# A change to a kernel

A Trainium2 kernel in raw Bass. Each change is traced through the code before it is run; then its result is given, and at the end why.

## The inputs

From the reference program:

~~~python
kernel_name = 'mk_macaron_d1_jaxref_r4_fb0402'
_drawn_inputs = setup_inputs
def setup_inputs(seed: int=0):
    np.random.seed(seed)
    _w = jnp.asarray
    def _L0_attn_setup():
        import jax, jax.numpy as jnp
        import numpy as np
        DIM_EMB = 256
        NUM_HEADS = 16
        DIM_HEAD = DIM_EMB // NUM_HEADS
        key = jax.random.key(seed)
        k1, k2, k3 = jax.random.split(key, 3)
        x = jax.random.normal(k1, (4, 512, DIM_EMB), dtype=jnp.float32)
        w_qkv = jax.random.normal(k2, (3 * NUM_HEADS * DIM_HEAD, DIM_EMB), dtype=jnp.float32) * DIM_EMB ** (-0.5)
        w_out = jax.random.normal(k3, (DIM_EMB, NUM_HEADS * DIM_HEAD), dtype=jnp.float32) * (NUM_HEADS * DIM_HEAD) ** (-0.5)
        return {'x': x, 'w_qkv': w_qkv, 'w_out': w_out}
    _L0_attn_in = _L0_attn_setup()
    def _L0_ffn_setup():
        import jax, jax.numpy as jnp
        import numpy as np
        BLOCK = 16
        _GRID = jnp.array([0.0, 0.5, 1.0, 1.5, 2.0, 3.0, 4.0, 6.0], dtype=jnp.float32)
        _MID = jnp.array([0.25, 0.75, 1.25, 1.75, 2.5, 3.5, 5.0], dtype=jnp.float32)
        def fp4_quant_dequant(x):
            shape = x.shape
            xb = x.reshape(shape[:-1] + (shape[-1] // BLOCK, BLOCK))
            scale = jnp.max(jnp.abs(xb), axis=-1, keepdims=True) / 6.0
            scale = jnp.maximum(scale, jnp.float32(1e-12))
            xn = xb / scale
            idx = jnp.searchsorted(_MID, jnp.abs(xn))
            q = _GRID[idx] * jnp.sign(xn) * scale
            return q.reshape(shape)
        def fp4_linear(x, w):
            xq = fp4_quant_dequant(x)
            wq = fp4_quant_dequant(w)
            return jnp.einsum('bsk,nk->bsn', xq, wq)
        key = jax.random.key(seed)
        k1, k2, k3, k4 = jax.random.split(key, 4)
        H, I = (256, 704)
        x = jax.random.normal(k1, (4, 1024, H), dtype=jnp.float32)
        w_gate = jax.random.normal(k2, (I, H), dtype=jnp.float32) * 0.02
        w_up = jax.random.normal(k3, (I, H), dtype=jnp.float32) * 0.02
        w_down = jax.random.normal(k4, (H, I), dtype=jnp.float32) * 0.02
        return {'x': x, 'w_gate': w_gate, 'w_up': w_up, 'w_down': w_down}
    _L0_ffn_in = _L0_ffn_setup()
    _d = {'L0_attn_x': _L0_attn_in['x'], 'L0_attn_w_qkv': _L0_attn_in['w_qkv'], 'L0_attn_w_out': _L0_attn_in['w_out'], 'L0_ffn_w_gate': _L0_ffn_in['w_gate'], 'L0_ffn_w_up': _L0_ffn_in['w_up'], 'L0_ffn_w_down': _L0_ffn_in['w_down']}
    _x0 = _d['L0_attn_x']
    _d['L0_attn_x'] = jax.random.normal(jax.random.fold_in(jax.random.key(seed), 1), (4, 2048, 256), dtype=_x0.dtype)
    del _x0
    return _d
def setup_inputs(seed=0):
    import zlib
    import numpy as np
    out = dict(_drawn_inputs(seed))
    spreads = {}
    factors = {}
    for name, (base, spread) in spreads.items():
        noise = np.random.default_rng([zlib.crc32(name.encode()), seed]).standard_normal(out[name].shape)
        drawn = base * np.exp(spread * noise) if base else spread * noise
        out[name] = jnp.asarray(drawn.astype(out[name].dtype))
    for name, factor in factors.items():
        out[name] = (out[name] * factor).astype(out[name].dtype)
    return out
~~~

## The kernel

This version passes the check below. Parts that the changes do not touch are left out, as marked.

~~~python
from contextlib import ExitStack
import numpy as np
import concourse.bass as bass
from concourse import mybir
ALU = mybir.AluOpType
ACT = mybir.ActivationFunctionType
AX = mybir.AxisListType
F32 = mybir.dt.float32
BF16 = mybir.dt.bfloat16
I32 = mybir.dt.int32
P = 128
D = 256
I = 704
H = 16
DH = 16
B, S = 4, 2048
KT = S // P
NT = B * KT
KD = D // P
FC = 6
BLK = 16
HW = I // 2
LAST = I - (FC - 1) * P
# ... lines 24 to 26 left out
SHRINK = 1.0 + 2.0**-22
TINY = 1e-12
def blocks_of(ap):
    return ap.rearrange("p (b k) -> p b k", k=BLK)
def spread(scale, width):
    return scale.unsqueeze(2).broadcast_to([P, width // BLK, BLK])
def staged(eng, step, n, back, ahead, unroll=2):
    lo = -(-(back + 2) // unroll) * unroll
    hi = lo + (n - ahead - lo) // unroll * unroll
    for i in range(-ahead, lo):
        step(i, i % unroll, lambda k, i=i: 0 <= i + k < n)
    with eng.Fori(lo, hi - unroll + 1, unroll) as i:
        for u in range(unroll):
            step(i + u, u, lambda k: True)
    for i in range(hi, n + back):
        step(i, i % unroll, lambda k, i=i: 0 <= i + k < n)
# ... lines 43 to 46 left out
PAIRS = 6 * DH
# ... lines 48 to 63 left out
def weights_phase(nc, m, x, w_qkv, w_out, w_gate, w_up, w_down):
    GU = 2 * I // P
    W1, W2 = GU * D, KD * I
    with ExitStack() as ctx:
        def sb(name, shape, dt=F32):
            return ctx.enter_context(nc.sbuf_tensor(name, shape, dt))
        def sem(name):
            return ctx.enter_context(nc.semaphore(name))
        raw = sb("w_raw", [P, W1 + W2])
        gu, dn = raw[:, 0:W1], raw[:, W1:W1 + W2]
        gu3 = gu.rearrange("p (r d) -> p r d", d=D)
        dn3 = dn.rearrange("p (r i) -> p r i", i=I)
        qkv_raw = sb("qkv_raw", [P, 6, D])
        out_raw = sb("out_raw", [P, KD, D])
# ... lines 78 to 81 left out
        ps = ctx.enter_context(nc.psum_tensor("w_ps", [P, 8, 512], F32))
        gate_loaded, ffn_loaded, proj_loaded = sem("gate_w_loaded"), sem("ffn_w_loaded"), sem("proj_w_loaded")
        half = I - (I // P) * P
        full = I // P
        x_loaded = [sem(f"x_loaded{b}") for b in range(B)]
        ident_zero, ident_ready = sem("ident_zero"), sem("ident_ready")
        dve_step = sem("w_dve_step")
        ROUNDERS = 8
        gu_quantised, dn_step = sem("gate_up_quantised"), sem("w_down_step")
        DN_STEPS = 3
        turned, kept = sem("w_turned"), sem("w_kept")
        jobs = []
        for k in range(KD):
# ... lines 95 to 98 left out
            jobs.append(([out_raw[:, j, k * P:(k + 1) * P] for j in range(KD)], m.w_outT[:, k, :], P))
        first_quantised = len(jobs)
        for k in range(KD):
# ... lines 102 to 106 left out
        for c in range(FC):
            rows = P if c < FC - 1 else LAST
            jobs.append(([dn3[:, j, c * P:c * P + rows] for j in range(KD)], m.w_dnT[0:rows, c, :], rows))
        with nc.Block() as block:
            @block.sync
            def _(sp):
                sp.dma_start(gu3[:, 0:full, :], w_gate[0:full * P, :].rearrange("(r p) d -> p r d", p=P)).then_inc(gate_loaded, 16)
                sp.dma_start(gu3[0:half, full, :], w_gate[full * P:I, :]).then_inc(ffn_loaded, 16)
                sp.dma_start(gu3[half:P, full, :], w_up[0:half, :]).then_inc(ffn_loaded, 16)
                sp.dma_start(gu3[:, full + 1:GU, :], w_up[half:I, :].rearrange("(r p) d -> p r d", p=P)).then_inc(ffn_loaded, 16)
# ... lines 117 to 122 left out
            def _(pool):
                nc.gpsimd.memset(m.ident[:], 0.0).then_inc(ident_zero, 1)
                nc.gpsimd.memset(m.ident_bf[:], 0.0).then_inc(ident_zero, 1)
                pool.wait_ge(ident_zero, 2)
                for t in (m.ident, m.ident_bf):
# ... lines 128 to 131 left out
                nc.gpsimd.tensor_tensor(s_dn, s_dn, r_dn, ALU.add).then_inc(dn_step, 1)
# ... lines 133 to 135 left out
                nc.gpsimd.tensor_tensor(blocks_of(dn), blocks_of(s_dn), spread(scale[:, W1 // BLK:], W2), ALU.mult).then_inc(dn_step, 1)
            @block.tensor
            def _(pe):
                pe.wait_ge(ident_ready, 2)
                pe.wait_ge(proj_loaded, 32)
                for j, (pieces, _, rows) in enumerate(jobs):
# ... lines 142 to 147 left out
                    for k, piece in enumerate(pieces):
                        last = nc.tensor.transpose(ps[0:rows, j % 8, k * P:(k + 1) * P], piece, m.ident[:])
                    last.then_inc(turned, 1)
            @block.scalar
            def _(act):
                for j, (pieces, to, rows) in enumerate(jobs):
                    act.wait_ge(turned, j + 1)
                    nc.scalar.copy(to, ps[0:rows, j % 8, 0:len(pieces) * P]).then_inc(kept, 1)
            @block.vector
            def _(dve):
                n = [0]
                def link(ins):
                    n[0] += 1
                    ins.then_inc(dve_step, 1)
# ... lines 162 to 167 stand in the diff
                dve.wait_ge(ffn_loaded, 64)
                link(nc.vector.tensor_reduce(amax[:, W0 // BLK:], blocks_of(raw[:, W0:]), AX.X, ALU.max, apply_absolute_value=True))
                nc.vector.tensor_scalar(scale[:], amax[:], 1.0 / 6.0, TINY, ALU.mult, ALU.max).then_inc(dve_step, 1)
                n[0] += 1
                link(nc.vector.tensor_scalar(inv[:], amax[:], SHRINK / 6.0, TINY, ALU.mult, ALU.max))
                link(nc.vector.reciprocal(inv[:], inv[:]))
                link(nc.vector.tensor_tensor(blocks_of(scaled), blocks_of(raw[:]), spread(inv[:], W), ALU.mult))
                link(nc.vector.tensor_scalar(rounder.bitcast(I32), scaled.bitcast(I32), EXPONENT, None, ALU.bitwise_and))
                link(nc.vector.tensor_scalar(rounder, rounder, 1.0, ROUNDER, ALU.max, ALU.mult))
                link(nc.vector.tensor_tensor(scaled[:, 0:W1], scaled[:, 0:W1], rounder[:, 0:W1], ALU.add))
                link(nc.vector.tensor_tensor(scaled[:, 0:W1], scaled[:, 0:W1], rounder[:, 0:W1], ALU.subtract))
                nc.vector.tensor_tensor(blocks_of(gu), blocks_of(scaled[:, 0:W1]), spread(scale[:, 0:W1 // BLK], W1), ALU.mult).then_inc(gu_quantised, 1)
                for b in range(B):
                    dve.wait_ge(x_loaded[b], 16)
                    for t in range(b * KT, (b + 1) * KT):
                        nc.vector.bn_stats(m.stats[:, t, :], m.x[:, t, :])
def norm_phase(nc, m, tag):
    with ExitStack() as ctx:
        def sb(name):
            return ctx.enter_context(nc.sbuf_tensor(f"{name}_{tag}", [P, NT], F32))
# ... lines 188 to 191 left out
        mean_e, m2_e, mean_o, m2_o = (m.stats[:, :, k] for k in (1, 2, 4, 5))
        with nc.Block() as block:
            @block.vector
            def _(dve):
# ... lines 196 to 200 left out
                link(nc.vector.tensor_tensor(mean[:], mean_e, mean_o, ALU.add))
                link(nc.vector.tensor_scalar(mean[:], mean[:], -0.5, None, ALU.mult))
                link(nc.vector.tensor_tensor(diff[:], mean_e, mean_o, ALU.subtract))
                link(nc.vector.tensor_tensor(diff[:], diff[:], diff[:], ALU.mult))
                link(nc.vector.tensor_tensor(var[:], m2_e, m2_o, ALU.add))
                link(nc.vector.scalar_tensor_tensor(out=var[:], in0=diff[:], scalar=D / 4.0, in1=var[:], op0=ALU.mult, op1=ALU.add))
                link(nc.vector.tensor_scalar(var[:], var[:], 1.0 / D, EPS, ALU.mult, ALU.add))
                dve.wait_ge(rooted, 1)
                link(nc.vector.reciprocal(m.rstd[:], root[:]))
                link(nc.vector.tensor_tensor(corr[:], var[:], m.rstd[:], ALU.mult))
                link(nc.vector.tensor_tensor(corr[:], corr[:], m.rstd[:], ALU.mult))
                link(nc.vector.tensor_scalar(corr[:], corr[:], -0.5, 1.5, ALU.mult, ALU.add))
                link(nc.vector.tensor_tensor(m.rstd[:], m.rstd[:], corr[:], ALU.mult))
                link(nc.vector.tensor_tensor(m.shift[:], mean[:], m.rstd[:], ALU.mult))
# ... lines 215 to 217 left out
                nc.scalar.activation(root[:], var[:], ACT.Sqrt).then_inc(rooted, 1)
def ffn_phase(nc, m, tag, out):
    with ExitStack() as ctx:
        def sb(name, shape, dt=F32):
            return ctx.enter_context(nc.sbuf_tensor(f"{name}_{tag}", shape, dt))
        def sem(name):
            return ctx.enter_context(nc.semaphore(f"{name}_{tag}"))
        def bank(name, shape):
            return ctx.enter_context(nc.psum_tensor(f"{name}_{tag}", shape, F32))
        XB, HB = D // BLK, I // BLK
        z, zs, zq = (sb(n, [P, 2, D]) for n in ("z", "z_scaled", "z_quant"))
        zM, zr = (sb(n, [P, D]) for n in ("z_rounder", "z_rounded"))
        zamax = sb("z_amax", [P, XB])
        zscale, zinv = (sb(n, [P, 2, XB]) for n in ("z_scale", "z_inv"))
# ... lines 232 to 252 stand in the diff
        H_STEPS = 8
        gate = ps_gu[:, 0:2, 0:HW]
# ... lines 255 to 260 stand in the diff
                def step(i, q, live):
                    if live(1):
                        act.wait_ge(zT_turned, i + 2)
# ... lines 264 to 275 stand in the diff
                        nc.scalar.activation(z[:, q, :], m.x[:, i + 4, :], ACT.Identity,
                                             bias=m.shift[:, bass.ds(i + 4, 1)], scale=m.rstd[:, bass.ds(i + 4, 1)]).then_inc(z_ready, 1)
                    if live(0):
                        act.wait_ge(gu_done, i + 1)
# ... lines 280 to 299 stand in the diff
                            dve.wait_ge(pool_z, (i + 2) * PZ_STEPS)
                        nc.vector.tensor_scalar(zscale[:, 1 - q, :], zamax[:], SHRINK / 6.0, TINY, ALU.mult, ALU.max).then_inc(z_step, 1)
                    if z3:
                        dve.wait_ge(z_step, (i + 3) * Z_STEPS + 2)
                        nc.vector.reciprocal(zinv[:, 1 - q, :], zscale[:, 1 - q, :]).then_inc(z_step, 1)
                    if here:
# ... lines 306 to 313 stand in the diff
                    if here:
                        link(2)
                        if live(-2):
                            dve.wait_ge(hq_ready, i - 1)
                        nc.vector.tensor_scalar(hscale[:, q, :], hamax[:], SHRINK / 6.0, TINY, ALU.mult, ALU.max).then_inc(h_step, 1)
                    if here:
                        link(3)
                        nc.vector.reciprocal(hinv[:], hscale[:, q, :]).then_inc(h_step, 1)
                    if here:
                        link(4)
                        nc.vector.tensor_tensor(blocks_of(hs[:, q, :]), blocks_of(h[:]), spread(hinv[:], I), ALU.mult).then_inc(h_step, 1)
                    if z3:
                        dve.wait_ge(z_scaled, i + 4)
                        if live(2):
                            dve.wait_ge(pool_z, (i + 2) * PZ_STEPS + 2)
                        nc.vector.tensor_scalar(zM[:].bitcast(I32), zs[:, 1 - q, :].bitcast(I32), EXPONENT, None, ALU.bitwise_and).then_inc(m_step, 1)
                    if here:
                        link(5)
                        nc.vector.tensor_scalar(hM[:, q, :].bitcast(I32), hs[:, q, :].bitcast(I32), EXPONENT, None, ALU.bitwise_and).then_inc(h_step, 1)
                    if z3:
                        dve.wait_ge(m_step, (i + 3) * M_STEPS + 1)
                        nc.vector.tensor_scalar(zM[:], zM[:], 1.0, ROUNDER, ALU.max, ALU.mult).then_inc(m_step, 1)
                    if here:
                        link(6)
                        nc.vector.tensor_scalar(hM[:, q, :], hM[:, q, :], 1.0, ROUNDER, ALU.max, ALU.mult).then_inc(h_step, 1)
# ... lines 339 to 345 stand in the diff
                    if live(3):
                        pool.wait_ge(z_step, (i + 4) * Z_STEPS)
                        nc.gpsimd.tensor_tensor(blocks_of(zs[:, 1 - q, :]), blocks_of(z[:, 1 - q, :]), spread(zinv[:, 1 - q, :], D), ALU.mult).then_inc(z_scaled, 1)
                        pool.wait_ge(m_step, (i + 4) * M_STEPS)
                        nc.gpsimd.tensor_tensor(zr[:], zs[:, 1 - q, :], zM[:], ALU.add).then_inc(pool_z, 1)
                        pool.wait_ge(pool_z, (i + 3) * PZ_STEPS + 1)
                        nc.gpsimd.tensor_tensor(zr[:], zr[:], zM[:], ALU.subtract).then_inc(pool_z, 1)
                        pool.wait_ge(pool_z, (i + 3) * PZ_STEPS + 2)
                        if live(1):
                            pool.wait_ge(zT_turned, i + 2)
                        nc.gpsimd.tensor_tensor(blocks_of(zq[:, 1 - q, :]), blocks_of(zr[:]), spread(zscale[:, 1 - q, :], D), ALU.mult).then_inc(pool_z, 1)
                    if live(0):
                        pool.wait_ge(h_step, (i + 1) * H_STEPS)
                        if live(-1):
                            pool.wait_ge(hq_ready, i)
                        nc.gpsimd.tensor_tensor(hr[:], hs[:, q, :], hM[:, q, :], ALU.subtract).then_inc(hr_ready, 1)
# ... lines 362 to 369 stand in the diff
                    pe.wait_ge(pool_z, (i + 2) * PZ_STEPS)
                    if live(0):
                        pe.wait_ge(zT_kept, i + 1)
                    for k in range(KD):
                        last = nc.tensor.transpose(ps_zT[:, k * P:(k + 1) * P], zq[:, 1 - q, k * P:(k + 1) * P], m.ident[:])
                    last.then_inc(zT_turned, 1)
                def step(i, q, live):
# ... lines 377 to 389 stand in the diff
                        if live(-1):
                            pe.wait_ge(h_step, (i - 1) * H_STEPS + 1)
                        for k in range(KD):
                            for c in range(4):
                                last = nc.tensor.matmul(ps_gu[:, c, 0:HW], zT[:, q, k * P:(k + 1) * P],
                                                        m.w_guT[:, k, c * HW:(c + 1) * HW], start=(k == 0), stop=(k == KD - 1))
# ... lines 396 to 411 stand in the diff
                    G = 4
                    result = out.rearrange("b (p k) d -> b p k d", k=KT)
                    with sp.Fori(0, B) as b:
                        for j in range(KT // G):
                            sp.wait_ge(x_done, b * KT + (j + 1) * G)
                            sp.dma_start(result[b, :, j * G:(j + 1) * G, :],
                                         m.x[:, bass.ds(b * KT + j * G, G), :]).then_inc(stored, 16)
                    sp.wait_ge(stored, 16 * NT // G)
def project_phase(nc, m):
    C = 4
    NC = NT // C
    W = C * P
    MAX_FROM = NC // 2
    DUOS = 2 * KT // (NC - MAX_FROM)
    with ExitStack() as ctx:
        def sb(name, shape, dt=F32):
            return ctx.enter_context(nc.sbuf_tensor(name, shape, dt))
        def sem(name):
            return ctx.enter_context(nc.semaphore(name))
        y = sb("y", [P, C, D])
        yT = sb("yT", [P, 2, KD, W])
        parts = sb("qk_parts", [P, 2, 3, 4, W], BF16)
        rest = sb("qk_rest", [P, 4, W])
        ps_T = ctx.enter_context(nc.psum_tensor("ps_yT", [P, KD, W], F32))
        ps_qk = ctx.enter_context(nc.psum_tensor("ps_qk", [P, 4, W], F32))
        ps_v = ctx.enter_context(nc.psum_tensor("ps_v", [P, C, D], F32))
        y_ready, y_turned, yT_kept = sem("y_ready"), sem("y_turned"), sem("yT_kept")
        qk_done, v_done, v_kept = sem("qk_done"), sem("v_done"), sem("v_kept")
        high, rested, middle, low = sem("high_part"), sem("rest_ready"), sem("middle_part"), sem("low_part")
        parts_stored = [sem("parts_stored0"), sem("parts_stored1")]
        STORES = 6
        duo_full, duo_used = sem("duo_full"), sem("duo_used")
        def chunks(eng, step):
            for i in range(-2, C):
                step(i, i % 2, lambda k, i=i: 0 <= i + k < NC, False)
            for lo, hi, maxima in ((C, MAX_FROM, False), (MAX_FROM, NC - 2, True)):
                with eng.Fori(lo, hi - 1, 2) as i:
                    for u in range(2):
                        step(i + u, u, lambda k: True, maxima)
            for i in range(NC - 2, NC + 2):
                step(i, i % 2, lambda k, i=i: 0 <= i + k < NC, i < NC)
        with nc.Block() as block:
            @block.scalar
            def _(act):
                def step(i, q, live, maxima):
                    if live(1):
                        act.wait_ge(y_turned, i + 2)
                        if live(-1):
                            act.wait_ge(v_done, i)
                        nc.scalar.copy(yT[:, 1 - q], ps_T[:]).then_inc(yT_kept, 1)
                    if live(-1):
                        act.wait_ge(rested, i)
                        nc.scalar.copy(parts[:, 1 - q, 1], rest[:]).then_inc(middle, 1)
                    if live(2):
                        if live(1):
                            act.wait_ge(y_turned, i + 2)
                        for j in range(C):
                            t = (i + 2) * C + j
                            last = nc.scalar.activation(y[:, j, :], m.x[:, t, :], ACT.Identity,
                                                        bias=m.shift[:, bass.ds(t, 1)], scale=m.rstd[:, bass.ds(t, 1)])
                        last.then_inc(y_ready, 1)
                    if live(0):
                        act.wait_ge(qk_done, i + 1)
                        if live(-2):
                            act.wait_ge(parts_stored[q], (i // 2) * (16 * STORES) if isinstance(i, int) else (i - q) * (8 * STORES))
                        nc.scalar.copy(parts[:, q, 0], ps_qk[:]).then_inc(high, 1)
                chunks(act, step)
            @block.tensor
            def _(pe):
                def duo(i, r, live):
# ... lines 482 to 487 left out
                    for e in range(2):
                        kb = 2 * (r % 2) + e
                        last = nc.tensor.matmul(ps_T[:, e, :], m.Q0[0:PAIRS, bass.ds((i - MAX_FROM) * (DUOS // 2 * P) + r // 2 * P, P)],
                                                m.K0[0:PAIRS, kb * W:(kb + 1) * W], start=True, stop=True)
                    last.then_inc(duo_full, 1)
                def step(i, q, live, maxima):
                    if live(1):
                        pe.wait_ge(y_ready, i + 2)
                        if live(0):
                            pe.wait_ge(yT_kept, i + 1)
                        for j in range(C):
                            for k in range(KD):
                                last = nc.tensor.transpose(ps_T[:, k, j * P:(j + 1) * P], y[:, j, k * P:(k + 1) * P], m.ident[:])
                        last.then_inc(y_turned, 1)
                    if live(0):
                        pe.wait_ge(yT_kept, i + 1)
                        if live(-1):
                            pe.wait_ge(rested, i)
                        for f in range(4):
                            for k in range(KD):
                                last = nc.tensor.matmul(ps_qk[:, f, :], m.w_qkvT[:, k, f * P:(f + 1) * P], yT[:, q, k, :],
                                                        start=(k == 0), stop=(k == KD - 1))
                            if f == 3:
                                last.then_inc(qk_done, 1)
                            if maxima:
                                duo(i, f, live)
                        if live(-1):
                            pe.wait_ge(v_kept, i)
                        for j in range(C):
                            for k in range(KD):
                                last = nc.tensor.matmul(ps_v[:, j, :], yT[:, q, k, j * P:(j + 1) * P], m.w_qkvT[:, k, 2 * D:3 * D],
                                                        start=(k == 0), stop=(k == KD - 1))
                        last.then_inc(v_done, 1)
                        if maxima:
                            pe.wait_ge(duo_used, (i - MAX_FROM) * DUOS + DUOS)
                chunks(pe, step)
            @block.vector
            def _(dve):
                v_at = m.va.rearrange("p (b h k d) -> p b k h d", b=B, h=H, d=DH)
                def body(b, maxima):
                    for cc in range(NC // B):
                        if maxima:
                            for r in range(DUOS):
# ... lines 531 to 533 left out
                                nc.vector.tensor_reduce(at, ps_T[:], AX.X, ALU.max).then_inc(duo_used, 1)
# ... lines 535 to 539 left out
                        for j in range(C):
                            last = nc.vector.tensor_copy(v_at[:, b, cc * C + j], ps_v[:, j].rearrange("p (h d) -> p h d", d=DH))
                        last.then_inc(v_kept, 1)
# ... lines 543 to 553 left out
            def _(sp):
                def store(b):
                    for cc in range(NC // B):
                        sp.wait_ge(low, b * (NC // B) + cc + 1)
                        for s in range(2):
                            for part in range(3):
                                rows = m.qk_parts[s, part].rearrange("(b f p) t -> b p f t", b=B, p=P)
                                sp.dma_start(rows[b, :, :, cc * W:(cc + 1) * W],
# ... lines 562 to 570 left out
def attend_phase(nc, m):
# ... lines 572 to 576 left out
    STRIP = 32
# ... lines 578 to 583 left out
    with ExitStack() as ctx:
        def sb(name, shape, dt=F32):
            return ctx.enter_context(nc.sbuf_tensor(name, shape, dt))
        def sem(name):
            return ctx.enter_context(nc.semaphore(name))
        Q = [m.Q0] + [sb(f"Q{s}", [ROWS, S], BF16) for s in range(1, SLOTS)]
        K = [m.K0] + [sb(f"K{s}", [ROWS, S], BF16) for s in range(1, SLOTS)]
        V = [sb(f"V{s}", [P, KT, 32]) for s in range(SLOTS)]
        probs = sb("probs", [P, 4, HALF])
        OT = sb("OT", [P, 512])
# ... lines 594 to 599 left out
        ps_s = ctx.enter_context(nc.psum_tensor("ps_s", [P, 2, HALF], F32))
        ps_o = ctx.enter_context(nc.psum_tensor("ps_o", [P, 512], F32))
        ps_b = ctx.enter_context(nc.psum_tensor("ps_b", [P, RING, 512], F32))
        qk_loaded = [m.qk_loaded0] + [sem(f"qk_loaded{s}") for s in range(1, SLOTS)]
        v_ready, ones_set = sem("v_ready"), sem("ones_set")
        bank_full, bank_free = sem("bank_full"), sem("bank_free")
        neg_ready, neg_step, neg_loaded = sem("neg_ready"), sem("neg_step"), sem("neg_loaded")
        scored, exped, pv_done = sem("scored"), sem("exped"), sem("pv_done")
        o_kept, inv_done, rows_set = sem("o_kept"), sem("inv_done"), sem("rows_of_ones_set")
# ... lines 609 to 636 left out
        with nc.Block() as block:
# ... lines 638 to 689 left out
            def _(act):
                def keep_o(g):
# ... lines 692 to 694 left out
                    nc.scalar.copy(OT[:], ps_o[:]).then_inc(o_kept, 1)
# ... lines 696 to 707 left out
            def _(dve):
                def unit(ring, s, k):
                    n, bank = ring.next()
                    dve.wait_ge(bank_full, n + 1)
                    nc.vector.tensor_reduce(mx[:, s, k // 4, bass.ds(k % 4, 1)], ps_b[:, bank, :], AX.X, ALU.max).then_inc(bank_free, 1)
# ... lines 713 to 716 left out
                def keep_neg(ring, n):
                    at, bank = ring.next()
# ... lines 719 to 721 left out
                    nc.vector.tensor_copy(neg_T[:], ps_b[0:3 * KT, bank].bitcast(BF16)[:, 0:P]).then_inc(bank_free, 1)
                def normalise(ring, g):
                    at, bank = ring.next()
# ... lines 725 to 730 left out
                    nc.vector.tensor_tensor(to[:, g - 1], o[:, :, :, 0:DH],
                                            denom[:].unsqueeze(3).broadcast_to([P, 4, 4, DH]), ALU.mult).then_inc(bank_free, 1)
# ... lines 733 to 757 left out
            def _(pe):
                def take(ring):
                    n, bank = ring.next()
# ... lines 761 to 763 left out
                def unit(ring, n, s, k):
# ... lines 765 to 769 left out
                    bank = take(ring)
                    for j in range(0, P, STRIP):
                        last = nc.tensor.matmul(ps_b[j:j + STRIP, bank, :], Q[s][0:PAIRS, qt * P + j:qt * P + j + STRIP],
                                                K[s][0:PAIRS, kb * 512:(kb + 1) * 512], start=True, stop=True)
                    last.then_inc(bank_full, 1)
                def turn_neg(ring, n):
                    pe.wait_ge(neg_step, (n + 1) * NEG_STEPS)
                    bank = take(ring)
                    nc.tensor.transpose(ps_b[:, bank].bitcast(BF16)[:, 0:P], neg_padded[:], m.ident_bf[:]).then_inc(bank_full, 1)
                def turn_o(ring, g):
                    pe.wait_ge(o_kept, g)
                    bank = take(ring)
                    for j in range(4):
                        last = nc.tensor.transpose(ps_b[:, bank, j * P:(j + 1) * P], OT[:, j * P:(j + 1) * P], m.ident[:])
                    last.then_inc(bank_full, 1)
                def values(g, s, kt):
# ... lines 786 to 790 left out
                    for c in range(4):
                        last = nc.tensor.matmul(ps_o[32 * c:32 * c + 32, :], V[s][:, kt, :],
                                                probs[:, (2 * kt + c // 2) % 4, (c % 2) * 512:(c % 2 + 1) * 512],
                                                start=(kt == 0), stop=(kt == KT - 1))
                    last.then_inc(pv_done, 1)
                def body(g, s):
# ... lines 797 to 799 left out
                    for kt in range(KT):
                        for maxima, c in ORDER:
# ... lines 802 to 811 left out
                            for j in range(0, P, STRIP):
                                last = nc.tensor.matmul(ps_s[j:j + STRIP, half, (c % 2) * 512:(c % 2 + 1) * 512],
                                                        K[s][:, kt * P + j:kt * P + j + STRIP],
                                                        Q[s][:, c * 512:(c + 1) * 512], start=True, stop=True)
                            if c % 2:
                                last.then_inc(scored, 1)
# ... lines 818 to 834 left out
def merge_phase(nc, m):
    G = 4
    NG = NT // G
    with ExitStack() as ctx:
        def sb(name, shape, dt=F32):
            return ctx.enter_context(nc.sbuf_tensor(name, shape, dt))
        def sem(name):
            return ctx.enter_context(nc.semaphore(name))
        a = sb("a", [P, 2, G, H, DH])
        aT = sb("aT", [P, 2, G * KD, P])
        ps_T = ctx.enter_context(nc.psum_tensor("ps_aT", [P, 2, G * KD, P], F32))
        ps_y = ctx.enter_context(nc.psum_tensor("ps_y", [P, 2, G, D], F32))
        a_ready, a_turned, aT_kept = sem("a_ready"), sem("a_turned"), sem("aT_kept")
        y_done, x_done = sem("y_done"), sem("x2_done")
        with nc.Block() as block:
            @block.gpsimd
            def _(pool):
                heads = m.va.rearrange("p (b h k d) -> p b k h d", b=B, h=H, d=DH)
                def body(b):
                    for j in range(NG // B):
# ... lines 855 to 857 left out
                        for t in range(G):
                            last = nc.gpsimd.tensor_copy(a[:, j % 2, t], heads[:, b, j * G + t])
                        last.then_inc(a_ready, 1)
                batches(pool, body)
            @block.tensor
            def _(pe):
                def step(i, q, live):
                    if live(1):
                        pe.wait_ge(a_ready, i + 2)
                        if live(-1):
                            pe.wait_ge(aT_kept, i)
                        for t in range(G):
                            flat = a[:, 1 - q, t].rearrange("p h d -> p (h d)")
                            for k in range(KD):
                                last = nc.tensor.transpose(ps_T[:, 1 - q, t * KD + k, :], flat[:, k * P:(k + 1) * P], m.ident[:])
                        last.then_inc(a_turned, 1)
                    if live(0):
                        pe.wait_ge(aT_kept, i + 1)
                        if live(-2):
                            pe.wait_ge(x_done, i - 1)
                        for t in range(G):
                            for k in range(KD):
                                last = nc.tensor.matmul(ps_y[:, q, t, :], aT[:, q, t * KD + k, :], m.w_outT[:, k, :],
                                                        start=(k == 0), stop=(k == KD - 1))
                        last.then_inc(y_done, 1)
                staged(pe, step, NG, 2, 1)
            @block.scalar
            def _(act):
                def step(i, q, live):
                    if live(0):
                        act.wait_ge(a_turned, i + 1)
                        if live(-2):
                            act.wait_ge(y_done, i - 1)
                        nc.scalar.copy(aT[:, q], ps_T[:, q]).then_inc(aT_kept, 1)
                staged(act, step, NG, 2, 0)
            @block.vector
            def _(dve):
                def step(i, q, live):
                    if live(0):
                        dve.wait_ge(y_done, i + 1)
                        tiles = m.x[:, bass.ds(i * G, G), :]
                        nc.vector.tensor_tensor(tiles, ps_y[:, q], tiles, ALU.add).then_inc(x_done, 1)
                        dve.wait_ge(x_done, i + 1)
                        for t in range(G):
                            nc.vector.bn_stats(m.stats[:, i * G + t, :], m.x[:, i * G + t, :])
                staged(dve, step, NG, 2, 0)
def program(nc, x, w_qkv, w_out, w_gate, w_up, w_down, out, qk_parts):
    with ExitStack() as ctx:
        def sb(name, shape, dt=F32):
            return ctx.enter_context(nc.sbuf_tensor(name, shape, dt))
# ... lines 908 to 911 left out
        m.w_dnT = sb("w_dnT", [P, FC, D])
        m.w_qkvT = sb("w_qkvT", [P, KD, 3 * D])
        m.w_outT = sb("w_outT", [P, KD, D])
        m.ident = sb("ident", [P, P])
        m.ident_bf = sb("ident_bf", [P, P], BF16)
        m.stats = sb("stats", [P, NT, 6])
# ... lines 918 to 924 left out
        with ExitStack() as heads_only:
            m.Q0, m.K0 = (heads_only.enter_context(nc.sbuf_tensor(n, [ROWS, S], BF16)) for n in ("Q0", "K0"))
# ... lines 927 to 933 left out
def kernel(**inputs):
# ... lines 935 to 943 left out
    qk_parts = nc.dram_tensor("qk_parts_dram", (2, 3, B * H * DH, S), BF16, kind="Internal").ap()
# ... lines 945 to 947 left out
~~~

## The check

Each version is built for the chip and then run in the instruction-level simulator with its race detector on. The run must end, and the outputs must be finite and agree with the reference within bounds. A version can fail by a data race, a semaphore race, a deadlock, NaN or inf, wrong values, a read of memory that it has not written, or a refusal by the build. The simulator fills memory that was never written with NaN and refuses most reads of bytes that still belong to an earlier tile.

## Change 1, to the kernel above

~~~diff
--- before.py
+++ after.py
@@ -162,6 +162,7 @@
                     dve.wait_ge(dve_step, n[0])
                 W = W1 + W2
                 W0 = full * D
+                nc.vector.memset(m.w_dnT[LAST:P, FC - 1, :], 0.0)
                 dve.wait_ge(gate_loaded, 16)
                 nc.vector.tensor_reduce(amax[:, 0:W0 // BLK], blocks_of(raw[:, 0:W0]), AX.X, ALU.max, apply_absolute_value=True).then_inc(dve_step, 1)
                 n[0] += 1
@@ -232,21 +233,23 @@
         zT = sb("zT", [P, 2, KD * P])
         silu = sb("silu", [P, I])
         h, hr = (sb(n, [P, I]) for n in ("h", "h_rounded"))
-        hs, hM, hq = (sb(n, [P, 2, I]) for n in ("h_scaled", "h_rounder", "h_quant"))
+        hs, hM = (sb(n, [P, 2, I]) for n in ("h_scaled", "h_rounder"))
+        hq = sb("h_quant", [P, 2, FC * P])
         hamax, hinv = (sb(n, [P, HB]) for n in ("h_amax", "h_inv"))
         hscale = sb("h_scale", [P, 2, HB])
         hT = sb("hT", [P, 2, FC * P])
         ps_gu = bank("ps_gu", [P, 4, 512])
         ps_zT = bank("ps_zT", [P, 512])
         ps_hT = bank("ps_hT", [P, 1024])
-        ps_dn = bank("ps_dn", [P, 512])
+        ps_dn = bank("ps_dn", [P, 2, D])
         z_ready, z_step, z_scaled = sem("z_ready"), sem("z_step"), sem("z_scaled_ready")
         m_step, pool_z = sem("m_step"), sem("pool_z_step")
         zT_turned, zT_kept = sem("zT_turned"), sem("zT_kept")
         gu_done, silu_done, h_step, hr_ready, hq_ready = (sem(n) for n in ("gu_done", "silu_done", "h_step", "hr_ready", "hq_ready"))
         hT_turned, hT_kept, dn_done, x_done = sem("hT_turned"), sem("hT_kept"), sem("dn_done"), sem("x_done")
         stats_done = sem("stats_done")
-        stored = sem("stored")
+        stored, pad_set = sem("stored"), sem("pad_set")
+        AHEAD, LAG = 4, 3
         Z_STEPS = 3
         M_STEPS = 2
         PZ_STEPS = 3
@@ -255,6 +258,9 @@
         up = ps_gu[:, 2:4, 0:HW]
         def halves(ap):
             return ap.rearrange("p (a i) -> p a i", a=2)
+        def straight(step):
+            for i in range(-AHEAD, NT + LAG + 1):
+                step(i, i % 2, lambda k, i=i: 0 <= i + k < NT)
         with nc.Block() as block:
             @block.scalar
             def _(act):
@@ -264,12 +270,11 @@
                         if live(-1):
                             act.wait_ge(gu_done, i)
                         nc.scalar.copy(zT[:, 1 - q, :], ps_zT[:, 0:KD * P]).then_inc(zT_kept, 1)
-                    if live(-2):
-                        act.wait_ge(hT_turned, i - 1)
-                        if live(-4):
-                            act.wait_ge(dn_done, i - 3)
-                        nc.scalar.copy(hT[:, q, 0:(FC - 1) * P], ps_hT[:, 0:(FC - 1) * P])
-                        nc.scalar.copy(hT[0:LAST, q, (FC - 1) * P:], ps_hT[0:LAST, (FC - 1) * P:FC * P]).then_inc(hT_kept, 1)
+                    if live(-LAG):
+                        act.wait_ge(hT_turned, i - LAG + 1)
+                        if live(-LAG - 2):
+                            act.wait_ge(dn_done, i - LAG - 1)
+                        nc.scalar.copy(hT[:, 1 - q, :], ps_hT[:, 0:FC * P]).then_inc(hT_kept, 1)
                     if live(4):
                         if live(2):
                             act.wait_ge(z_scaled, i + 3)
@@ -280,20 +285,20 @@
                         if live(-1):
                             act.wait_ge(h_step, (i - 1) * H_STEPS + 1)
                         nc.scalar.activation(halves(silu[:]), gate, ACT.Silu, scale=1.0 / SHRINK).then_inc(silu_done, 1)
-                staged(act, step, NT, 4, 4)
+                straight(step)
             @block.vector
             def _(dve):
                 def step(i, q, live):
-                    here, z3, old = live(0), live(3), live(-3)
+                    here, z3, old = live(0), live(3), live(-LAG - 1)
                     def link(k):
                         dve.wait_ge(h_step, i * H_STEPS + k)
                     if z3:
                         dve.wait_ge(z_ready, i + 4)
                         nc.vector.tensor_reduce(zamax[:], blocks_of(z[:, 1 - q, :]), AX.X, ALU.max, apply_absolute_value=True).then_inc(z_step, 1)
                     if old:
-                        dve.wait_ge(dn_done, i - 2)
-                        nc.vector.scalar_tensor_tensor(out=m.x[:, i - 3, :], in0=ps_dn[:, 0:D], scalar=0.5 / SHRINK**2,
-                                                       in1=m.x[:, i - 3, :], op0=ALU.mult, op1=ALU.add).then_inc(x_done, 1)
+                        dve.wait_ge(dn_done, i - LAG)
+                        nc.vector.scalar_tensor_tensor(out=m.x[:, i - LAG - 1, :], in0=ps_dn[:, q, :], scalar=0.5 / SHRINK**2,
+                                                       in1=m.x[:, i - LAG - 1, :], op0=ALU.mult, op1=ALU.add).then_inc(x_done, 1)
                     if z3:
                         dve.wait_ge(z_step, (i + 3) * Z_STEPS + 1)
                         if live(1):
@@ -306,8 +311,8 @@
                         dve.wait_ge(silu_done, i + 1)
                         nc.vector.tensor_tensor(halves(h[:]), up, halves(silu[:]), ALU.mult).then_inc(h_step, 1)
                     if old and out is None:
-                        dve.wait_ge(x_done, i - 2)
-                        nc.vector.bn_stats(m.stats[:, i - 3, :], m.x[:, i - 3, :])
+                        dve.wait_ge(x_done, i - LAG)
+                        nc.vector.bn_stats(m.stats[:, i - LAG - 1, :], m.x[:, i - LAG - 1, :])
                     if here:
                         link(1)
                         nc.vector.tensor_reduce(hamax[:], blocks_of(h[:]), AX.X, ALU.max, apply_absolute_value=True).then_inc(h_step, 1)
@@ -339,7 +344,7 @@
                     if here:
                         link(7)
                         nc.vector.tensor_tensor(hs[:, q, :], hs[:, q, :], hM[:, q, :], ALU.add).then_inc(h_step, 1)
-                staged(dve, step, NT, 4, 4)
+                straight(step)
             @block.gpsimd
             def _(pool):
                 def step(i, q, live):
@@ -362,8 +367,9 @@
                         pool.wait_ge(hr_ready, i + 1)
                         if live(-2):
                             pool.wait_ge(hT_turned, i - 1)
-                        nc.gpsimd.tensor_tensor(blocks_of(hq[:, q, :]), blocks_of(hr[:]), spread(hscale[:, q, :], I), ALU.mult).then_inc(hq_ready, 1)
-                staged(pool, step, NT, 4, 4)
+                        nc.gpsimd.tensor_tensor(blocks_of(hq[:, q, 0:I]), blocks_of(hr[:]), spread(hscale[:, q, :], I), ALU.mult).then_inc(hq_ready, 1)
+                nc.gpsimd.memset(hq[:, :, I:], 0.0).then_inc(pad_set, 1)
+                straight(step)
             @block.tensor
             def _(pe):
                 def turn_z(i, q, live):
@@ -377,13 +383,12 @@
                     first = isinstance(i, int) and i == 0
                     if live(1) and not first:
                         turn_z(i, q, live)
-                    if live(-2):
-                        pe.wait_ge(hq_ready, i - 1)
-                        if live(-3):
-                            pe.wait_ge(hT_kept, i - 2)
+                    if live(-LAG):
+                        pe.wait_ge(hq_ready, i - LAG + 1)
+                        if live(-LAG - 1):
+                            pe.wait_ge(hT_kept, i - LAG)
                         for c in range(FC):
-                            rows = P if c < FC - 1 else LAST
-                            last = nc.tensor.transpose(ps_hT[0:rows, c * P:(c + 1) * P], hq[:, q, c * P:c * P + rows], m.ident[:])
+                            last = nc.tensor.transpose(ps_hT[:, c * P:(c + 1) * P], hq[:, 1 - q, c * P:(c + 1) * P], m.ident[:])
                         last.then_inc(hT_turned, 1)
                     if live(0):
                         pe.wait_ge(zT_kept, i + 1)
@@ -396,16 +401,16 @@
                         last.then_inc(gu_done, 1)
                     if first:
                         turn_z(i, q, live)
-                    if live(-2):
-                        pe.wait_ge(hT_kept, i - 1)
-                        if live(-3):
-                            pe.wait_ge(x_done, i - 2)
+                    if live(-LAG):
+                        pe.wait_ge(hT_kept, i - LAG + 1)
+                        if live(-LAG - 2):
+                            pe.wait_ge(x_done, i - LAG - 1)
                         for c in range(FC):
-                            rows = P if c < FC - 1 else LAST
-                            last = nc.tensor.matmul(ps_dn[:, 0:D], hT[0:rows, q, c * P:(c + 1) * P], m.w_dnT[0:rows, c, :],
+                            last = nc.tensor.matmul(ps_dn[:, 1 - q, :], hT[:, 1 - q, c * P:(c + 1) * P], m.w_dnT[:, c, :],
                                                     start=(c == 0), stop=(c == FC - 1))
                         last.then_inc(dn_done, 1)
-                staged(pe, step, NT, 4, 4)
+                pe.wait_ge(pad_set, 1)
+                straight(step)
             if out is not None:
                 @block.sync
                 def _(sp):
~~~

### Trace

1. The diff, hunk by hunk.
 - Weights: a VectorE memset of `m.w_dnT[LAST:P, FC - 1, :]`.
 - Buffers: `hq` grows to [P, 2, 768]. `ps_dn` becomes [P, 2, D]. `pad_set`, `AHEAD, LAG = 4, 3` are new.
 - `straight` replaces `staged` on four engines.
 - ScalarE: the hT copy moves to tile i-3, slot 1-q, as one full copy.
 - VectorE: the residual add and bn_stats move to tile i-4 and read `ps_dn[:, q, :]`.
 - GpSimd: `hq[:, q, 0:I]` is written, and the pad is set to zero once.
 - TensorE: transposes and down matmuls use tile i-3, full 128 rows and `ps_dn[:, 1 - q, :]`. The `x_done` wait changes.

2. The weight pad. LAST = 704 - 5*128 = 64, so the memset covers partitions 64..127 of chunk 5. ScalarE's copy to `m.w_dnT[0:rows, c, :]` with rows = 64 writes partitions 0..63, so the two are disjoint. The memset carries no increment. Its reader is the down matmul in a later `nc.Block()`, the same boundary that the final `bn_stats` of this block relies on for `m.stats`. The neighbouring reduce writes `amax`, which is unrelated, and `n[0]` is not disturbed.

3. The hq pad. `hq[:, :, I:]` is columns 704..767 of both slots. It is written once by `memset(...).then_inc(pad_set, 1)`, and TensorE runs `pe.wait_ge(pad_set, 1)` before its loop. Later writes stop at column 704, so the pad stays zero. The transpose for c = 5 reads columns 640..767, all written. Its output fills 128 rows of `ps_hT` columns 640..767, so the full ScalarE copy of 768 columns finds written data. The matmul then multiplies zero rows by zero weights. Values are unchanged. The growth is 512 bytes per partition.

4. The loop. `range(-4, 64 + 3 + 1)` runs i = -4..67. The first z tile is made at i = -4 (live(4)); the last residual add is tile 63 at i = 67. All guards are evaluated with integers, so `first` is true only at i = 0, where tile 1's z transpose follows gu(0), as the old prologue did.

5. Slots and counts for hq and hT. At i = 3, TensorE waits `hq_ready` 1 and transposes tile 0 from slot 1-1 = 0, which GpSimd filled at step 0. At i = 4 it waits `hq_ready` 2 and `hT_kept` 1, so `ps_hT` has been drained of tile 0. GpSimd's reuse of slot 0 for tile 2 waits `hT_turned` 1. ScalarE's copy at i = 5 (tile 2, slot 0) waits `dn_done` 1, tile 0's matmuls. At i = 40: tile 37, `hT_turned` 38, `dn_done` 36, which is tile 35, the previous user of slot 1. These counts fit.

6. Can the longer lag lock? GpSimd step i needs `hT_turned` i-1, given by TensorE step i+1 at its head. That step needs pool_z (i+3)*3, given by GpSimd step i-1. TensorE must first finish step i, whose down part needs `hT_kept` i-2 (ScalarE step i, before silu) and `x_done` i-4 (VectorE step i-1, near its start). VectorE step i-1 needs `dn_done` i-4, from TensorE step i-2. ScalarE step i needs `z_scaled` i+3 from GpSimd step i-1. Every edge goes to an earlier step or to an earlier place in the same one, so no cycle appears. At the tail, i = 67 waits `dn_done` 64, given at TensorE i = 66.

7. `ps_dn` by element. [P, 2, 256] fp32 is 2048 bytes per partition, exactly one bank. The phase now uses 4 + 1 + 2 + 1 = 8 banks, as before. Tile t lives in half t % 2: TensorE i = 3 writes tile 0 in half 0, i = 4 writes tile 1 in half 1, and VectorE i = 4 reads tile 0 in half 0. Tile 2 at i = 5 waits `x_done` 1, so half 0 has been read. No element is overwritten early.

8. `ps_dn` by bank. Is VectorE's read of one half ordered against TensorE's write of the other? Previously `pe.wait_ge(x_done, i - 2)` came before tile i-2, meaning that every earlier tile had been read. Now it is `x_done` >= i-4, guarded by `live(-LAG - 2)`, covering tiles up to i-5 only. The read of tile i-4 is left out.
 At i = 4 there is no `x_done` wait at all. VectorE's read of tile 0 needs `dn_done` 1. TensorE's write of tile 1 may follow as soon as `hT_kept` 2 arrives.

9. Could another wait close it indirectly? TensorE at step 4 has also waited pool_z 18, which comes from GpSimd step 2 and VectorE step 2; zT_kept 5, from ScalarE step 3; and `h_step` 3*8+1 = 25, from VectorE step 3's product. `hT_kept` 2 comes from ScalarE step 4, whose earlier waits reach no further than VectorE step 3. The read of tile 0 stands in VectorE step 4, after all of these. In the other direction `dn_done` 1 covers only tile 0. The read and the write are unordered. At i = 40 the pair is the same: tile 36 read, tile 37 written, `x_done` >= 36 covering tiles 0..35.

10. Does the disjointness of the halves excuse it? The Trainium skill's PSUM page says that a TensorE write and a VectorE access in one bank and quadrant collide even at disjoint columns, and tells authors to guard by bank and quadrant, not by address. Both accesses cover all 128 partitions, hence all four quadrants. `start=True` clears written bits in the whole bank but no data, and tile i-4's group is already finished, so values would survive the clear.

11. How often would they meet in time? TensorE's down matmuls of step i usually run during VectorE step i-1, since gu(i) is released by that step's product. The read opens VectorE step i, somewhat later. A real overlap may be rare, but nothing forbids it, and a check of ordering does not need it to happen.

12. Weighing. Padding, loop ranges, slots and semaphore counts hold, and no deadlock or unwritten read shows. The one fault is the shared `ps_dn` bank: the weakened `x_done` wait lets TensorE write one half while VectorE reads the other, from i = 4 on. The forecast is a PSUM bank conflict reported as a race. The remaining doubt is whether the detector compares by bank or only by bytes; by bytes alone the version would pass.

Verdict before the run: it fails with a data race (chance of passing: 30 in 100).

### Result

The version failed with a data race.

~~~text
PsumBankConflict: PSUM bank conflict (core 0): DVE READ(ps_dn_f1) and the earlier PE WRITE(ps_dn_f1) both use PSUM bank 7, partitions 0-31, and nothing orders them: the earlier instruction is PE instruction #126 and engine DVE is only synchronized with PE instructions through #104.
Prior Instruction I-4209 :  PE Matmult out=[dt.float32@ps_dn_f1_set+256:[[512, 128], [1, 256]]] in=[dt.float32@w_dnT_set+1280:[[1536, 128], [1, 256]], dt.float32@hT_f1_set+1408:[[1536, 128], [1, 128]]] start_tensor_calc=False stop_tensor_calc=True tile_size=(128, 128) tile_position=(0, 0)  update:S[dn_done_f1]++1
Current Instruction I-1191 : DVE TensorScalarPtr wait:S[dn_done_f1]>=1 out=[dt.float32@x_res_set:[[16384, 128], [1, 256]]] in=[dt.float32@ps_dn_f1_set:[[512, 128], [1, 256]], 0.49999976158150616, dt.float32@x_res_set:[[16384, 128], [1, 256]]] op0=AluOpType.mult reverse0=False op1=AluOpType.add reverse1=False apply_transpose=False is_tensor_scalar_addr=False is_scalar_tensor_tensor=True is_tensor_tensor_scan=False negate_second_output=False  update:S[x_done_f1]++1
~~~

## Trying a fix

Steps 8 and 9 found it: the PE write at `ps_dn_f1_set+256` is tile 1 in half 1, and the DVE read waiting for `dn_done_f1` 1 is tile 0 in half 0, both in bank 7. The repair must make PE wait for that read.

~~~diff
--- before.py
+++ after.py
@@ -404,6 +404,6 @@
                     if live(-LAG):
                         pe.wait_ge(hT_kept, i - LAG + 1)
-                        if live(-LAG - 2):
-                            pe.wait_ge(x_done, i - LAG - 1)
+                        if live(-LAG - 1):
+                            pe.wait_ge(x_done, i - LAG)
                         for c in range(FC):
                             last = nc.tensor.matmul(ps_dn[:, 1 - q, :], hT[:, 1 - q, c * P:(c + 1) * P], m.w_dnT[:, c, :],
~~~

At i = 4 TensorE now waits `x_done` 1, and at i = 66 it waits 63, so every earlier tile has been read before the bank is written. VectorE's read in step i needs `dn_done` i-3 from TensorE step i-1, and `z_ready` i+4 needs nothing from the down part of TensorE step i, so no cycle appears. No bank or buffer grows. The remaining risk is a later fault that the first conflict hid. Chance of passing: 90 in 100.

The patched version passed the check.

The run confirms that the order added by `x_done` >= i-3 clears the race and does not deadlock; the patched version was not run on a chip. The patch cures the fault.

The cause's "must make PE wait for that read" is too strong: a separate bank for each half would also do if a bank were free, but the phase's four PSUM tensors already fill all eight. With one bank, the patch gives up the overlap of one tile's down matmuls with VectorE's read of the previous tile.

## Why change 1 failed

The deciding rule is in the Trainium skill's PSUM page: two engines' accesses to one bank and quadrant must be ordered by the program, even at disjoint columns. `[P, 2, D]` in fp32 is one 2 KiB bank.

The kernel before the change also used one bank, but `pe.wait_ge(x_done, i - 2)` made every earlier read finish first.

A chip would raise a collision and mostly return wrong read data if the two overlapped in time (not run).

The trace in hindsight. The forecast before the first run was right, by the right cause. Steps 8 and 9 decided it: the wait omits tile i-4's read, and no other wait supplies it.

Step 6 is false in "Every edge goes to an earlier step or to an earlier place in the same one": its own first edge goes from GpSimd step i to TensorE step i+1, because `hT_turned` i-1 is tile i-2, transposed at i-2+3. Its other edges recount correctly for the failing version. The patched version leaves that first edge as it is, and its run ends.

Step 1 is false where it has bn_stats read `ps_dn[:, q, :]`: only the residual add reads it, and bn_stats reads `m.x`; nothing later rests on this.

Step 11's timing is a guess that no run shows. Step 12's doubt, bank or bytes, is settled: the checker compares banks.

To carry over. When two engines use different parts of a PSUM tile, check whether the parts share a 2 KiB bank and a 32-partition quadrant; if so, some wait must order the accesses, even at disjoint columns. A reuse wait loosened by one tile can drop that order.
